# A change to a kernel

A Trainium2 kernel in raw Bass. Each change is traced through the code before it is run; then its result is given, and at the end why.

## The inputs

From the reference program:

~~~python
kernel_name = 'mk_gps_d1_gnn_r8_bf3e38'
~~~

The reference program's inputs, by name, type and shape:

~~~text
x: float32 [1250, 768]
src: int32 [21250]
dst: int32 [21250]
L0_gnn_norm_g: float32 [768]
L0_gnn_norm_b: float32 [768]
L0_gnn_W1: float32 [768, 768]
L0_gnn_a_src1: float32 [4, 192]
L0_gnn_a_dst1: float32 [4, 192]
L0_gnn_b1: float32 [768]
L0_gnn_W2: float32 [768, 192]
L0_gnn_a_src2: float32 [2, 96]
L0_gnn_a_dst2: float32 [2, 96]
L0_gnn_b2: float32 [192]
L0_gnn_Wu: float32 [960, 768]
L0_gnn_bu: float32 [768]
L0_mix_qkv_w: float32 [768, 2304]
L0_mix_qkv_b: float32 [2304]
L0_mix_proj_w: float32 [768, 768]
L0_mix_proj_b: float32 [768]
L0_mix_fc1_w: float32 [768, 3072]
L0_mix_fc1_b: float32 [3072]
L0_mix_fc2_w: float32 [3072, 768]
L0_mix_fc2_b: float32 [768]
L0_mix_ln1_w: float32 [768]
L0_mix_ln1_b: float32 [768]
L0_mix_ln2_w: float32 [768]
L0_mix_ln2_b: float32 [768]
L0_ffn_router_w: float32 [4, 768]
L0_ffn_router_b: float32 [4]
L0_ffn_w1: float32 [4, 768, 1536]
L0_ffn_b1: float32 [4, 1536]
L0_ffn_w2: float32 [4, 1536, 768]
L0_ffn_b2: float32 [4, 768]
L0_ffn_ln_g: float32 [768]
L0_ffn_ln_b: float32 [768]
~~~

## The kernel

This version passes the check below. Parts that the changes do not touch are left out, as marked.

~~~python
from contextlib import ExitStack
import concourse.bass as bass
from concourse import mybir
N = 1250
D = 768
TP = 125
NT = N // TP
CH = 418
NCH = 3
NS = CH * NCH
CHUNKS = ((0, 418), (418, 416), (834, 416))
P = 128
KT = D // P
HD2 = D // 2
# ... lines 15 to 25 left out
GK = 4
# ... lines 27 to 41 left out
        self.eng, self.sem, self.n = eng, sem, 0
    def link(self, ins):
        ins.then_inc(self.sem, 1)
        self.n = self.n + 1
        self.eng.wait_ge(self.sem, self.n)
# ... lines 47 to 57 left out
PG_WU, PG_W1, PG_W2, PG_WB, PG_KV, PG_Q, PG_PJ, PG_MLP = 0, 6, 12, 14, 16, 28, 34, 40
NRAW = 3
# ... lines 60 to 67 left out
def page_landed(i):
    return 16 * sum(page_loads(p) for p in range(i % NRAW, i + 1, NRAW))
ALL_GROUPS = MLP_GROUPS + TOPK * EXP_GROUPS
JOBS = GK * NCH
STEPS1, STEPS = NT * H1, NT * (H1 + H2)
QJOBS = NCH * KT
# ... lines 74 to 76 left out
def up_order(group):
    if group == 0:
        return [(b, c) for c in range(NCH) for b in range(GK - 1)] + [(GK - 1, c) for c in range(NCH)]
    return [(b, c) for b in range(GK) for c in range(NCH)]
def up_last(u):
    group, b = divmod(u, GK)
    return JOBS * group + max(n for n, (b_, c) in enumerate(up_order(group)) if b_ == b) + 1
# ... lines 84 to 93 stand in the diff
    return 2, (i - STEPS1) // H2, (i - STEPS1) % H2
def every(i, first, per, job):
    if i >= first and (i - first) % per == 0 and (i - first) // per < NT:
        job((i - first) // per)
def gps_layer(nc, A, out):
    ctx = ExitStack()
    with ctx:
        sems = {}
        kept = {}
        def follow(kind, *parts):
            before = 0
            for name, n in parts:
                kept[name] = (kind, before)
                before += n
        follow("pe_once", ("v_tr", 1), ("e_tr", 1), ("e_bb", 1), ("e_row", 1), ("r_log", 1), ("r_gb", 1))
        follow("pe_rows", ("x_tr", NT), ("wt_mm", NT), ("g_mm", NT), ("kv_mm", 2 * NT), ("qg_mm", QJOBS), ("pj_mm", NT))
        follow("pe_side", ("c0_mm", KT), ("ssb_mm", NT), ("ssb2_mm", NT), ("xm_tr", NT), ("l_tr", NT), ("y_tr", NT))
        follow("pe_sums", ("e_acc", NT), ("at_o", STEPS), ("kvp", 2 * NT))
        follow("pe_back", ("at_tr", 3 * STEPS), ("q_ap", QJOBS))
        follow("pe_out", ("o1_tr", NT), ("o2_tr", NT))
        follow("pe_layer", ("h2_mm", NT), ("wb_mm", NT))
        follow("dve_once", ("e_f", 2), ("e_cmm", 2), ("e_ec", 1), ("e_bc", 1), ("bnd", 1), ("ln_v", 1), ("ln_r", 1), ("sn", 2), ("kvf", 2),
               ("r_pool", 1), ("r_idx", 1), ("r_d", 1), ("r_gates", 1), ("f_last", 1))
        follow("dve_rows", ("wt_ev", NT), ("g_ev", NT), ("h2_ev", NT), ("xg_ev", NT), ("kv_ev", 2 * NT), ("l_x1", NT), ("b2_add", 2 * NT), ("f_m", NT))
        for k in ("st", "ag", "rc", "sd", "rs", "xh"):
            follow(f"norm_{k}", (f"l_{k}", NT), (f"y_{k}", NT), (f"f_{k}", NT))
        def sem(name):
            name = kept.get(name, (name, 0))[0]
            if name not in sems:
                sems[name] = ctx.enter_context(nc.semaphore(name))
            return sems[name]
        def at(name, value):
            return sem(name), value + kept.get(name, (name, 0))[1]
        def sb(name, shape, dt, stack=ctx):
            return stack.enter_context(nc.sbuf_tensor(name, shape, dt))
# ... lines 129 to 131 left out
        wt_d = dram("wt_d", (NT, TP, D), fp32)
# ... lines 133 to 135 left out
        x_t = A["x"].rearrange("(i t) d -> i t d", t=TP)
# ... lines 137 to 142 left out
        mv = sb("mv", [TP, NT, 2], fp32)
        st = sb("st", [TP, NT, 2, 6], fp32)
        ve = sb("ve", [TP, 4, NT], fp32)
        rs = sb("rs", [TP, 3, NT], fp32)
        nm = sb("nm", [TP, NT], fp32)
        S = sb("S", [TP, NT, 8], fp32)
# ... lines 149 to 164 left out
        raw = [sb(f"raw{q}", [P, D], fp32) for q in range(NRAW)]
# ... lines 166 to 187 left out
        RX = area([("X_hi", [P, KT, N], f32r), ("X_lo", [P, KT, N], f32r)],
# ... lines 189 to 197 left out
        RT = area([("TOK", [TP, NT, D], fp32)],
# ... lines 199 to 204 left out
        RM = area([("iota", [TP, NS], fp16), ("D1z", [TP, TP], fp16), ("identb", [TP, TP], bf16), ("Zs", [TP, 2 * CH + TP], bf16)]
# ... lines 206 to 219 left out
        RW = area(pages("wu", range(KT)),
# ... lines 221 to 223 left out
        RE = area([("bbc", [P, KT, TP], fp32), ("c0", [TP, D], fp32), ("a1", [TP, 2, D], fp32), ("bu", [TP, D], fp32),
                   ("xu0", [TP, D], fp32), ("xu1", [TP, D], fp32), ("fx", [P, KT, TP], fp32)],
                  [("c0_", [P, KT, TP], fp32), ("c0__", [TP, D], fp32), ("a1_", [TP, 2, D], fp32), ("dg0", [TP, H1, TP], fp32),
                   ("dg1", [TP, H1, TP], fp32), ("pr", [TP, 8, C1], fp32)],
                  [("a2", [TP, 4, C2], fp32), ("w2c0", [P, 4, 2 * C1], f32r), ("w2c1", [P, 2, 2 * C1], f32r)]
                  + [(f"wb_{h}{k}", [C2, D], f32r) for k in range(H2) for h in ("hi", "lo")] + [("rr1", [TP, N], fp32)],
# ... lines 230 to 236 left out
        X_hi, X_lo, TOK, G, TK = RX["X_hi"], RX["X_lo"], RT["TOK"], RT["G"], RT["TK"]
        def page_list(area_, tag, n=KT):
            return [(area_[f"{tag}_hi{k}"], area_[f"{tag}_lo{k}"]) for k in range(n)]
        wu, w1, wq, wp, dw = (page_list(*a) for a in ((RW, "wu"), (RM, "w1"), (RM, "wq"), (RW, "wp"), (RW, "dw", GK)))
# ... lines 241 to 247 left out
        X = [(X_hi[:, k, :], X_lo[:, k, :]) for k in range(KT)]
        pa = ctx.enter_context(nc.psum_tensor("pa", [P, 4, 512], fp32))
        pb = ctx.enter_context(nc.psum_tensor("pb", [P, 4, 512], fp32))
        def wide(t, s):
            return t[0:TP, 2 * s:2 * s + 2, 0:HD2]
        def w2(ap):
            return ap.rearrange("p (c n) -> p c n", c=2)
        def vcol(name, k, parts=P):
            if isinstance(k, int):
                return V[0:parts, VC[name] + k:VC[name] + k + 1]
            return V[0:parts, ds(k + VC[name], 1)]
        def sums(i):
            return (pa[:, 3, :], pb[:, 0 if i < STEPS1 else 3, :])[i % 2]
        def apply_banks(r):
            return ((pb[:, 2, :], pb[:, 3, :]), (pa[:, 0, :], pa[:, 3, :]))[r % 2]
        def project_slot(t):
# ... lines 264 to 269 stand in the diff
            return (bank4 if m < 4 else bank2)[0:parts, (m % 4) * n:(m % 4 + 1) * n]
        block = ctx.enter_context(nc.Block())
        @block.sync
        def _(sp):
            vst = RM["t0_0"]
            for v, name in enumerate(("src", "dst")):
                sp.dma_start(RM["ei"][:, v, :], A[name].rearrange("(r e) -> r e", e=EPAIR)).then_inc(sem("e_in"), 16)
            r = 0
            for name, k in VROWS:
                sp.dma_start(vst[r:r + k, 0:P], A[name][0:k * P].rearrange("(r p) -> r p", p=P)).then_inc(sem("v_in"), 16)
                r += k
            r = 0
            for name, k in VROWS2:
# ... lines 283 to 324 stand in the diff
                page_load(i, (raw[i % NRAW][:, 0:n * C1].rearrange("p (k n) -> p k n", n=C1), w2s[:, 4 * k:4 * k + n, :]))
            for k in range(H2):
                i = PG_WB + k
                page_load(i, (raw[i % NRAW][0:C2, :], A["gnn_Wu"][D + k * C2:D + (k + 1) * C2, :]))
            def count_loads(L):
# ... lines 330 to 334 left out
            def kv_load(g, k):
                i = kv_page(g, k)
                rows = A["mix_qkv_w"].rearrange("(k p) n -> k p n", p=P)[k]
                page_load(i, (raw[i % NRAW][:, 0:HD2], rows[:, D + g * HD2:D + (g + 1) * HD2]),
                          (raw[i % NRAW][:, HD2:D], rows[:, 2 * D + g * HD2:2 * D + (g + 1) * HD2]))
            sp.wait_ge(*at("g_mm", NT))
# ... lines 341 to 345 left out
            for v, name in enumerate(("gnn_a_src2", "gnn_a_dst2")):
                sp.dma_start(RE["a2"][:, 2 * v:2 * v + 2, :].rearrange("p h c -> p (h c)"),
                             A[name].rearrange("h c -> (h c)").partition_broadcast(TP)).then_inc(sem("a2_in"), 16)
# ... lines 349 to 353 left out
            for s in range(2):
                sp.wait_ge(*at(f"wt_out{s}", 16 * NT // 2))
            for t in range(2):
                sp.dma_start(RX[f"xw{t}"][:], wt_d[t]).then_inc(sem(f"xw_in{t}"), 16)
            for t in range(-3, NT):
# ... lines 359 to 364 left out
                if t + 2 < NT:
                    sp.wait_ge(*at(f"xg_out{t % 2}", 16 * (t // 2 + 1)))
                    sp.dma_start(RX[f"xw{t % 2}"][:], wt_d[t + 2]).then_inc(sem(f"xw_in{t % 2}"), 16)
            for g in range(2):
                for v in range(2):
                    o = (1 + v) * D + g * HD2
                    sp.dma_start(RT[f"kvb{g}"][:, v, :], A["mix_qkv_b"][o:o + HD2].partition_broadcast(TP)).then_inc(sem("kvb_in"), 16)
# ... lines 372 to 392 left out
            sp.wait_ge(*at("qg_mm", QJOBS))
            sp.dma_start(RM["pb_row"][:], A["mix_proj_b"].partition_broadcast(TP)).then_inc(sem("pb_in"), 16)
# ... lines 395 to 416 left out
            for e in range(TOPK):
                ei_ = sp.value_load(rti[0:1, e:e + 1], min_val=0, max_val=EXP - 1)
                for g in range(EXP_GROUPS):
                    G_ = MLP_GROUPS + EXP_GROUPS * e + g
                    for b in range(GK):
                        src = w1e[:, ds(ei_, 1), :, (GK * g + b) * P:(GK * g + b + 1) * P]
# ... lines 423 to 426 left out
                    if e == TOPK - 1 and g == 1:
                        for v, name in enumerate(("ffn_ln_g", "ffn_ln_b")):
                            sp.wait_ge(*at("b2_add", NT * (v + 1)))
                            sp.dma_start(RW[f"b2r{v}"][:], A[name].partition_broadcast(TP)).then_inc(sem("gb_in"), 16)
                    for k in range(GK):
                        src = w2e[:, ds(ei_, 1), GK * g + k:GK * g + k + 1, :]
# ... lines 433 to 446 left out
        def _(pe):
            def token_tile(slot, t, blocks, weights, pages_=None):
                cols = columns(t)
                for k, ((xh_, xl_), (wh_, wl_)) in enumerate(zip(blocks, weights)):
                    if pages_ is not None and t == 0:
                        pe.wait_ge(*at("bw_split", pages_[k] + 1))
                    for n, (x_, w_) in enumerate(((xh_, wh_), (xh_, wl_), (xl_, wh_))):
                        for c in range(2):
                            last = nc.tensor.matmul(slot[:, c, :], x_[:, cols], w_[:, c * HD2:(c + 1) * HD2],
                                                    start=(k == 0 and n == 0), stop=(k == len(blocks) - 1 and n == 2))
                return last
            def six_transposes(bank4, bank2, src):
                for m in range(KT):
                    last = nc.tensor.transpose(six(bank4, bank2, m), src[:, m * P:(m + 1) * P], ident[0:TP, 0:TP])
                return last
# ... lines 462 to 476 left out
            for k in range(2):
                last = nc.tensor.matmul(pb[0:NT, 2, k * P:k * P + NEP], RM["cmm"][:, k, :], ident[0:NEP, 0:NEP], start=True, stop=True)
            last.then_inc(sem("e_bb"), 1)
            pe.wait_ge(*at("e_bc", 1))
            nc.tensor.matmul(pb[0:1, 3, 0:NT], RM["bc"][:, 0:1], ident[0:NT, 0:NT], start=True, stop=True)
# ... lines 482 to 494 stand in the diff
                    nc.tensor.matmul(acc[0:TP, c, 0:CH], RM["identb"][:], RM["Zs"][:, o:o + CH], start=True, stop=False)
                with pe.Fori(0, loops) as p:
                    for q in range(RING):
                        pe.wait_ge(*at(f"oh{q}", p + before + 1))
                        for c in range(NCH):
                            last = nc.tensor.matmul(acc[0:TP, c, 0:CH], RM[f"D1h{q}"][:], RM[f"S1h{q}"][:, c * CH:(c + 1) * CH],
                                                    start=False, stop=False)
                        last.then_inc(sem(f"oh_used{q}"), 1)
                for c in range(NCH):
                    last = nc.tensor.matmul(acc[0:TP, c, 0:CH], RM["D1z"][:], RM["iota"][:, 0:CH], start=False, stop=True)
                last.then_inc(sem("e_acc"), 1)
            def x_transposes(u):
# ... lines 507 to 547 stand in the diff
            spread(NT - 1)
            def weights_back(i):
                pe.wait_ge(*at("at_ex", i + 1))
                for q, (a, b) in enumerate(GROUPS):
                    if i:
                        pe.wait_ge(*at("at_ev" if q else "at_e0", 2 * (i - 1) + q if q else i))
                    for j in range(a, b):
                        last = nc.tensor.transpose(pa[0:TP, q, (j - a) * TP:(j - a + 1) * TP], sm[i % 3][:, columns(j)], ident[0:TP, 0:TP])
# ... lines 556 to 568 left out
            def out1_back(t):
# ... lines 570 to 572 left out
                six_transposes(pb[:, 2, :], pb[:, 3, :], RX[f"out1_{t % 2}"][:]).then_inc(sem("o1_tr"), 1)
            def second_layer(t):
                pe.wait_ge(*at("o1_lo", t + 1))
                pe.wait_ge(*at("bw_split", PG_W2 + 2))
# ... lines 577 to 594 left out
            def out2_wu(t):
                pe.wait_ge(*at("o2_lo", t + 1))
                pe.wait_ge(*at("bw_split", PG_WB + H2))
# ... lines 598 to 625 left out
            def mix_back(t):
# ... lines 627 to 629 left out
                six_transposes(pa[:, 1, :], pa[:, 2, :], RT[f"xs{t % 2}"][:]).then_inc(sem("xm_tr"), 1)
# ... lines 631 to 641 left out
            for n in range(2 * NT):
# ... lines 643 to 647 left out
                token_tile(wide(pb, n % 2), t, X, kvw[g], [kv_page(g, k) for k in range(KT)]).then_inc(sem("kv_mm"), 1)
# ... lines 649 to 652 left out
            def q_job(r):
# ... lines 654 to 657 left out
                for kk in range(KT):
                    if r == 0:
                        pe.wait_ge(*at("bw_split", PG_Q + kk + 1))
# ... lines 661 to 664 left out
                last.then_inc(sem("qg_mm"), 1)
# ... lines 666 to 706 left out
            def project(t):
                pe.wait_ge(*at("att", KT * (chunk_of(t) + 1)))
                if t == 0:
                    pe.wait_ge(*at("q_e", QJOBS))
                if t == 1:
                    pe.wait_ge(*at("z_ok", NCH))
                if t >= 2:
                    pe.wait_ge(*at("l_x1", t - 1))
                token_tile(project_slot(t), t, X, wp, [PG_PJ + k for k in range(KT)]).then_inc(sem("pj_mm"), 1)
            def tile_back(t):
                pe.wait_ge(*at("l_xh", t + 1))
                if t < 2:
                    pe.wait_ge(*at("att", QJOBS - 1 + t))
                else:
                    pe.wait_ge(*at("l_ev", t - 1))
                six_transposes(*apply_banks(t), RM[f"xl{t % 2}"]).then_inc(sem("l_tr"), 1)
# ... lines 723 to 732 left out
            def up_job(group, b, c, j):
                o, n = CHUNKS[c]
                wh_, wl_ = uw[(GK * group + b) % 3]
                pe.wait_ge(*at("bw_split", up_page(group, b) + 1))
# ... lines 737 to 743 left out
            def down_job(group, t):
# ... lines 745 to 747 left out
                pe.wait_ge(*at("h_lo", JOBS * group + JOBS - NCH + chunk_of(t) + 1))
# ... lines 749 to 792 left out
            nc.tensor.matmul(pa[:, 0, 8:8 + TOPK], ones_row[:], rt[0:1, 20:20 + TOPK], start=True, stop=True).then_inc(sem("r_gb"), 1)
# ... lines 794 to 799 left out
        def _(pool):
# ... lines 801 to 842 left out
            def split(i, hi, lo, src):
                pool.wait_ge(*at(f"bw_in{i % NRAW}", page_landed(i)))
                ch.link(g_.tensor_copy(hi, src))
                g_.tensor_tensor(lo, src, hi.bitcast(fp32), ALU.subtract).then_inc(sem("bw_split"), 1)
            def split_page(i, pair):
                split(i, pair[0][:], pair[1][:], raw[i % NRAW][:])
            for k in range(3):
                split_page(PG_WU + k, wu[k])
            pool.wait_ge(*at("bu_in", 32))
            g_.tensor_tensor(RE["bu"][:], RE["bu"][:], RE["xu1"][:], ALU.add).then_inc(sem("bu_ok"), 1)
            pool.wait_ge(*at("v_cp", 1))
# ... lines 854 to 883 stand in the diff
            pool.wait_ge(*at("g_mm", NT))
            g_.memset(RX["G2"][:, :, :, C2:C2 + 1], 1.0).then_inc(sem("g2_one"), 1)
            pool.wait_ge(*at("g_s", NT))
            pool.wait_ge(*at("ssb_mm", NT))
            for k in range(2):
                i, n = PG_W2 + k, (4, 2)[k]
                w = RE[f"w2c{k}"]
                split(i, w[:, :, 0:C1], w[:, :, C1:2 * C1], raw[i % NRAW][:, 0:n * C1].rearrange("p (k n) -> p k n", n=C1))
            for k in range(H2):
                i = PG_WB + k
                split(i, wbp[k][0][:], wbp[k][1][:], raw[i % NRAW][0:C2, :])
            for k in range(KT):
                split_page(kv_page(0, k), kvw[0][k])
# ... lines 897 to 900 left out
            for t in range(NT):
                xs = RT[f"xs{t % 2}"]
                pool.wait_ge(*at(f"xs_in{t % 2}", 16 * (t // 2 + 1)))
                g_.tensor_scalar(xs[:], xs[:], rs[:, 2, t:t + 1], None, ALU.mult).then_inc(sem("xs_sc"), 1)
# ... lines 905 to 908 left out
            pool.wait_ge(*at("kv_mm", NT))
# ... lines 910 to 922 left out
            g_.tensor_tensor(RE["n_lo"][:], KVf[:, :, 0:P], RE["n_hi"][:].bitcast(fp32), ALU.subtract).then_inc(sem("mats"), 1)
            pool.wait_ge(*at("kv_mm", 2 * NT))
# ... lines 925 to 938 left out
            def tile_bias(t):
                pool.wait_ge(*at(f"l_in{t % 3}", 32 * (t // 3 + 1)))
                g_.tensor_tensor(RM[f"xn{t % 3}"][:], RM[f"xn{t % 3}"][:], RM["pb_row"][:], ALU.add).then_inc(sem("l_pre"), 1)
# ... lines 942 to 944 left out
            pool.wait_ge(*at("att", QJOBS))
# ... lines 946 to 951 left out
            pool.wait_ge(*at("pj_mm", NT))
# ... lines 953 to 965 left out
            for t in range(NT):
                pool.wait_ge(*at(f"X2_in{t}", 16))
                g_.tensor_tensor(X2[:, t, :], X2[:, t, :], bt[:], ALU.add).then_inc(sem("f_x2"), 1)
            for t in range(NT - 1):
                pool.wait_ge(*at("f_x2", t + 1))
                pool.wait_ge(*at("f_m", t + 1))
                g_.tensor_tensor(TK[:, t, :], TK[:, t, :], X2[:, t, :], ALU.add).then_inc(sem("f_o"), 1)
        @block.scalar
        def _(act):
            A_ = nc.scalar.activation
            act.wait_ge(*at("v_tr", 1))
            A_(V[:, 0:NV1], pb[:, 0, 0:NV1], ACT.Copy)
# ... lines 978 to 1016 stand in the diff
                   scale=-NEG).then_inc(sem("ssb_ev"), 1)
            for t in range(NT):
                act.wait_ge(*at("g_s", t + 1))
                if t >= 2:
                    act.wait_ge(*at("ssb_mm", t - 1))
                for h in range(H1):
                    last = A_(RE[f"dg{t % 2}"][:, h, :], ident[0:TP, 0:TP], ACT.Identity, scale=S[:, t, h:h + 1])
# ... lines 1024 to 1030 left out
            def above(i):
# ... lines 1032 to 1034 left out
                src = RW["ssb"][:, h, :] if layer == 1 else RX["ssb2"][:, h, :]
                A_(rr[i % 2][:], src, ACT.Relu, scale=-(1 - NEG) / NEG, bias=s_dst(i)).then_inc(sem("at_r"), 1)
            def least_above(i):
                j = i % 4
                act.wait_ge(*at("at_mn", i + 1))
                A_(nb[:, 4 + j:5 + j], mx[:, j:j + 1], ACT.Relu, scale=-(1 - NEG) / NEG, bias=s_dst(i)).then_inc(sem("at_r1"), 1)
            def minus_max(i):
                j = i % 4
                act.wait_ge(*at("at_r1", i + 1))
                A_(nb[:, j:j + 1], nb[:, 4 + j:5 + j], ACT.Identity, scale=-1.0, bias=mx[:, j:j + 1]).then_inc(sem("at_nb"), 1)
            def weights(i):
# ... lines 1046 to 1048 left out
                A_(sm[i % 3][:], sm[i % 3][:], ACT.Exp, bias=nb[:, j:j + 1]).then_inc(sem("at_ex"), 1)
            def back_out(i):
# ... lines 1051 to 1053 left out
                A_(RX[f"PT{i % 2}"][:, 0:4 * TP], pa[0:TP, 0, 0:4 * TP], ACT.Copy).then_inc(sem("at_e0"), 1)
            def divided(i):
# ... lines 1056 to 1061 left out
                dst = RX[f"out{layer}_{t % 2}"][:, h * n:(h + 1) * n]
                A_(dst, sums(i)[0:TP, 0:n], ACT.Identity, scale=rden[:, j:j + 1]).then_inc(sem("at_n"), 1)
# ... lines 1064 to 1070 left out
            def h2_out(t):
                act.wait_ge(*at("h2_mm", t + 1))
                A_(RX["G2"][:, t, :, 0:C2], pb[0:TP, 1, C1:2 * C1].rearrange("p (g n) -> p g n", g=H2), ACT.Copy).then_inc(sem("h2_lo"), 1)
# ... lines 1074 to 1136 left out
            def x_out(t):
                act.wait_ge(*at("xm_tr", t + 1))
                if t >= 2:
                    act.wait_ge(*at("xm_lo", t - 1))
                for m in range(KT):
                    last = A_(RT[f"ft{t % 2}"][:, m, :], six(pa[:, 1, :], pa[:, 2, :], m), ACT.Identity,
                              scale=vcol("mix_ln1_w", m), bias=vcol("mix_ln1_b", m))
                last.then_inc(sem("xm_ev"), 1)
            x_out(0)
            x_out(1)
            for n in range(2 * NT):
# ... lines 1148 to 1150 left out
                A_(kx[:], kx[:], ACT.Relu).then_inc(sem("k_act"), 1)
                if n + 2 < NT:
                    x_out(n + 2)
            def q_parts(r):
                m, w = r % KT, CHUNKS[r // KT][1]
                act.wait_ge(*at("qg_mm", r + 1))
# ... lines 1157 to 1159 left out
                A_(RE[f"qr{r % 2}"][:, 0:w], pb[:, r % 2, 0:w], ACT.Relu, bias=vcol("mix_qkv_b", m)).then_inc(sem("q_e"), 1)
            def z_out(r):
# ... lines 1162 to 1165 left out
                A_(RE[f"zb{r % 2}"][:, 0:w], apply_banks(r)[1][:, 0:w], ACT.Copy).then_inc(sem("z_cp"), 1)
# ... lines 1167 to 1172 left out
            def root(tag, t, name):
                act.wait_ge(*at(f"{tag}_ag", t + 1))
                A_(ve[:, 3, t:t + 1], mv[:, t, 1:2], ACT.Sqrt, bias=eps[name]).then_inc(sem(f"{tag}_sd"), 1)
            def normal(tag, t, out_, in_):
                act.wait_ge(*at(f"{tag}_rs", t + 1))
                A_(out_, in_, ACT.Identity, scale=rs[:, 0, t:t + 1], bias=nm[:, t:t + 1]).then_inc(sem(f"{tag}_xh"), 1)
# ... lines 1179 to 1228 left out
            A_(rt[0:1, 17:18], rt[0:1, 16:17], ACT.Exp).then_inc(sem("r_e"), 1)
# ... lines 1230 to 1246 left out
        def _(dve):
# ... lines 1248 to 1276 left out
            v.tensor_scalar(bc[:, 2:3], bc[:, 5:6], -8388608.0, None, ALU.add).then_inc(sem("e_bc"), 1)
# ... lines 1278 to 1280 left out
            def one_hots(t):
                p0 = dve.value_load(bnd[0:1, t:t + 1], min_val=0, max_val=NEP - 1)
                loops = dve.value_load(bnd[0:1, NT + t:NT + t + 1], min_val=1, max_val=EW // 2)
                before = dve.value_load(bnd[0:1, 2 * NT + t:2 * NT + t + 1], min_val=0, max_val=NT * EW // 2)
                with dve.Fori(0, loops) as p:
                    for q in range(RING):
                        first = 2 * p + p0 + q // 2
                        dve.wait_ge(*at(f"oh_used{q}", p + before + 1))
                        v.tensor_scalar(RM[f"D1h{q}"][:], RM["iota"][:, columns(t)],
# ... lines 1290 to 1330 stand in the diff
            dve.wait_ge(*at("xn_out", 16 * NT))
            for t in range(NT):
# ... lines 1333 to 1339 stand in the diff
                    dve.wait_ge(*at("a1_in", 32))
                    for s in range(2):
                        dve.wait_ge(*at(f"wt_out{s}", 16 * NT // 2))
                dve.wait_ge(*at("g_ev", t + 1))
                for k in range(2):
                    for h in range(H1):
                        last = v.scalar_tensor_tensor(out=RE["pr"][:, 4 * k + h, :], in0=G[:, t, h, 0:C1], scalar=1.0,
                                                      in1=RE["a1"][:, k, h * C1:(h + 1) * C1], op0=ALU.mult, op1=ALU.mult,
# ... lines 1348 to 1350 left out
            v.tensor_scalar(Sp[:], S[:, :, 4:8], 1 - NEG, None, ALU.mult).then_inc(sem("sn"), 1)
            def masked(i):
# ... lines 1353 to 1358 left out
                src = RW["ssb"][:, h, :] if layer == 1 else RX["ssb2"][:, h, :]
                v.tensor_tensor_reduce(out=sm[i % 3][:], in0=src, in1=RX[f"md{L % 2}"][:], scale=1.0, scalar=3e38,
                                       op0=ALU.add, op1=ALU.min, accum_out=mx[:, i % 4:i % 4 + 1]).then_inc(sem("at_mn"), 1)
# ... lines 1362 to 1366 left out
            def back_out(i):
                if i >= 2:
                    dve.wait_ge(*at("at_o", i - 1))
                for q, (a, b) in enumerate(GROUPS):
                    if q:
                        dve.wait_ge(*at("at_tr", 3 * i + q + 1))
                        v.tensor_copy(RX[f"PT{i % 2}"][:, a * TP:b * TP], pa[0:TP, q, 0:(b - a) * TP]).then_inc(sem("at_ev"), 1)
# ... lines 1374 to 1385 left out
            def scores2(t):
                rows = RX["G2"][:, t, :, 0:C2]
                dve.wait_ge(*at("h2_lo", t + 1))
                v.tensor_tensor(rows, pb[0:TP, 1, 0:C1].rearrange("p (g n) -> p g n", g=H2), rows, ALU.add).then_inc(sem("h2_ev"), 1)
# ... lines 1390 to 1404 left out
            def graph_out(t):
# ... lines 1406 to 1408 left out
                v.tensor_tensor(w2(xw[:]), pb[0:TP, 0:2, 0:HD2], w2(xw[:]), ALU.add).then_inc(sem("xg_ev"), 1)
# ... lines 1410 to 1425 left out
            v.tensor_scalar(S2p[:], S2[:, :, 2:4], 1 - NEG, None, ALU.mult).then_inc(sem("sn"), 1)
# ... lines 1427 to 1441 left out
            def split_tile(t, ft, ready, done):
# ... lines 1443 to 1445 left out
                v.tensor_tensor(X_lo[:, :, cols], ft, X_hi[:, :, cols].bitcast(fp32), ALU.subtract).then_inc(sem(done), 1)
# ... lines 1447 to 1452 left out
            for n in range(2 * NT):
# ... lines 1454 to 1456 left out
                dve.wait_ge(*at("kv_mm", n + 1))
# ... lines 1458 to 1460 left out
                v.tensor_tensor(vt[:, :, 0:P], pb[0:TP, 2 * s + 1, 0:HD2].rearrange("p (m n) -> p m n", n=P),
                                RT[f"kvb{g}"][:, 1, :].rearrange("p (m n) -> p m n", n=P), ALU.add).then_inc(sem("kv_ev"), 1)
# ... lines 1463 to 1465 left out
                v.scalar_tensor_tensor(out=kt[:], in0=ke[:], scalar=1.0, in1=kx[:], op0=ALU.min, op1=ALU.add).then_inc(sem("k_ok"), 1)
                if n == NT:
                    dve.wait_ge(*at("kvp", NT))
                    v.tensor_copy(RT["KVf"][:, 0:3, :], pa[:, 3, 0:3 * (P + 2)].rearrange("p (m n) -> p m n", m=3)).then_inc(sem("kvf"), 1)
            dve.wait_ge(*at("kvp", 2 * NT))
            v.tensor_copy(RT["KVf"][:, 3:6, :], pa[:, 0, 0:3 * (P + 2)].rearrange("p (m n) -> p m n", m=3)).then_inc(sem("kvf"), 1)
            def queries(r):
# ... lines 1473 to 1480 left out
                v.tensor_tensor(ql, qe, qh.bitcast(fp32), ALU.subtract).then_inc(sem("q_lo"), 1)
            def denominators(c):
# ... lines 1483 to 1489 left out
                v.tensor_tensor(zl, zr, zh.bitcast(fp32), ALU.subtract).then_inc(sem("z_ok"), 1)
            def attended(r):
# ... lines 1492 to 1497 left out
                v.tensor_tensor(X_lo[:, m, o:o + w], at_, X_hi[:, m, o:o + w].bitcast(fp32), ALU.subtract).then_inc(sem("att"), 1)
# ... lines 1499 to 1508 left out
            def moments(tag, t, src):
# ... lines 1510 to 1513 left out
                v.bn_aggr(mv[:, t, :], st[:, t, :, :].rearrange("p k b -> p (k b)")).then_inc(sem(f"{tag}_ag"), 1)
            def scales(tag, t):
                dve.wait_ge(*at(f"{tag}_sd", t + 1))
                v.reciprocal(rs[:, 0, t:t + 1], ve[:, 3, t:t + 1]).then_inc(sem(f"{tag}_rc"), 1)
                dve.wait_ge(*at(f"{tag}_rc", t + 1))
                v.scalar_tensor_tensor(out=nm[:, t:t + 1], in0=mv[:, t, 0:1], scalar=-1.0, in1=rs[:, 0, t:t + 1],
                                       op0=ALU.mult, op1=ALU.mult).then_inc(sem(f"{tag}_rs"), 1)
            def residual(t):
                dve.wait_ge(*at("l_xh", t + 1))
                v.tensor_tensor(TK[:, t, :], TK[:, t, :], RM[f"xg{t % 3}"][:], ALU.add).then_inc(sem("l_tok"), 1)
            for t in range(NT):
                dve.wait_ge(*at("pj_mm", t + 1))
                dve.wait_ge(*at("l_pre", t + 1))
                v.tensor_tensor(w2(TK[:, t, :]), project_slot(t), w2(RM[f"xn{t % 3}"][:]), ALU.add).then_inc(sem("l_x1"), 1)
# ... lines 1528 to 1543 left out
            def hidden(group, mish=None, hook=lambda n: None):
                for n, (b, c) in enumerate(up_order(group)):
# ... lines 1546 to 1559 left out
                    v.tensor_tensor(hb_lo[b][:, o:o + w], z, hb_hi[b][:, o:o + w].bitcast(fp32), ALU.subtract).then_inc(sem("h_lo"), 1)
# ... lines 1561 to 1592 left out
            v.tensor_scalar(pooled[:], pooled[:], 1.0 / N, None, ALU.mult).then_inc(sem("r_pool"), 1)
# ... lines 1594 to 1599 left out
            v.tensor_tensor(rt[0:1, 16:17], rt[0:1, 9:10], rt[0:1, 8:9], ALU.subtract).then_inc(sem("r_d"), 1)
# ... lines 1601 to 1603 left out
            v.tensor_tensor(rt[0:1, 21:22], rt[0:1, 20:21], rt[0:1, 17:18], ALU.mult).then_inc(sem("r_gates"), 1)
# ... lines 1605 to 1608 left out
            def out_bias(e):
                row = RW[f"b2r{e}"]
                def add(n):
                    if n == 1:
                        dve.wait_ge(*at("b2_in", 16 * (e + 1)))
                    if 2 <= n < 2 + NT:
# ... lines 1615 to 1617 left out
                        v.scalar_tensor_tensor(out=TK[:, t, :], in0=row[:], scalar=gate[0:TP, e:e + 1], in1=TK[:, t, :],
                                               op0=ALU.mult, op1=ALU.add).then_inc(sem("b2_add"), 1)
# ... lines 1620 to 1636 left out
            def gained(t):
# ... lines 1638 to 1640 left out
                v.tensor_tensor(TK[:, t, :], TK[:, t, :], RW["b2r0"][:], ALU.mult).then_inc(sem("f_m"), 1)
# ... lines 1642 to 1672 left out
~~~

## The check

Each version is built for the chip and then run in the instruction-level simulator with its race detector on. The run must end, and the outputs must be finite and agree with the reference within bounds. A version can fail by a data race, a semaphore race, a deadlock, NaN or inf, wrong values, a read of memory that it has not written, or a refusal by the build. The simulator fills memory that was never written with NaN and refuses most reads of bytes that still belong to an earlier tile. The race detector takes semaphore waits and drains, with what follows from them, as order. Queue order serves between TensorE's matmuls and transposes, except in the row-tile case below; on another engine it does not order a compute instruction's write after an earlier compute instruction's read, whatever the distance. It also counts as data races, when nothing orders them, two engines on one PSUM bank and 32-partition quadrant, reads included; two matmuls from different row tiles of one tiling mode into one bank and quadrant; and two Pool instructions in which different Q7 cores both read or both write the same 16 partitions, the cores being counted from each operand's start partition. A wait on an engine's compute instruction covers its earlier compute instructions. Most reads of SBUF or PSUM bytes last written under another tensor's name are refused, padding included.

## Change 1, to the kernel above

~~~diff
--- before.py
+++ after.py
@@ -84,10 +84,11 @@
 def chunk_of(t):
     last = (t + 1) * TP - 1
     return max(c for c, (a, n) in enumerate(CHUNKS) if a <= last)
+XFIRST = 3
 def x_tiles(t):
-    return {3: (0,), 4: (1, 2), 5: (3, 4), 6: (5, 6), 7: (7, 8), 8: (9,)}.get(t, ())
+    return (t - XFIRST,) if t >= XFIRST else ()
 def ln_tiles(t):
-    return {0: (0, 1, 2, 3), 1: (4, 5, 6, 7), 2: (8, 9)}.get(t, ())
+    return {1: (0, 1, 2, 3), 2: (4, 5, 6, 7), 3: (8, 9)}.get(t, ())
 def step_of(i):
     if i < STEPS1:
         return 1, i // H1, i % H1
@@ -264,6 +265,10 @@
             return (pb[0:TP, 0:2, 0:HD2], pa[0:TP, 1:3, 0:HD2])[t % 2]
         def q_slot(r):
             return (r - QLAST + 2) % QRING
+        def edge_sums(t):
+            return pb if t in (1, XFIRST) else pa
+        def graph_slot(u):
+            return wide(pa if u >= NT - XFIRST - 1 and (u - NT + XFIRST) % 2 else pb, 0)
         def columns(t):
             return slice(t * TP, (t + 1) * TP)
         def six(bank4, bank2, m, parts=P, n=TP):
@@ -283,42 +288,53 @@
                 sp.dma_start(vst[r:r + k, P:2 * P], A[name].rearrange("e (r p) -> (e r) p", p=P)).then_inc(sem("v_in"), 16)
                 r += k
             sp.dma_start(vst[0:2, 2 * P:2 * P + C2], A["gnn_b2"].rearrange("(r p) -> r p", p=C2)).then_inc(sem("v_in"), 16)
-            for t in range(NT):
-                sp.dma_start(TOK[:, t, :], x_t[t]).then_inc(sem(f"x_in{t % 2}"), 16)
+            def rows_page(i, W, k, c=0):
+                page_load(i, (raw[i % NRAW][:], W.rearrange("(k p) n -> k p n", p=P)[k, :, c:c + D]))
+            def page_load(i, *srcs):
+                if i >= NRAW:
+                    sp.wait_ge(*at("bw_split", i - NRAW + 1))
+                for dst, src in srcs:
+                    sp.dma_start(dst, src).then_inc(sem(f"bw_in{i % NRAW}"), 16)
+            for n in range(3):
+                for t in ln_tiles(n + 1):
+                    sp.dma_start(TOK[:, t, :], x_t[t]).then_inc(sem(f"x_in{n}"), 16)
+                if n == 0:
+                    for k in range(3):
+                        rows_page(PG_WU + k, A["gnn_Wu"][0:D, :], k)
             sp.dma_start(rb[:], A["ffn_router_b"].rearrange("(a n) -> a n", a=1)).then_inc(sem("rb_in"), 16)
             sp.dma_start(RE["bu"][:], A["gnn_bu"].partition_broadcast(TP)).then_inc(sem("bu_in"), 16)
             sp.dma_start(RE["xu1"][:], A["mix_fc2_b"].partition_broadcast(TP)).then_inc(sem("bu_in"), 16)
             sp.dma_start(RE["a1"][:, 0, :], A["gnn_a_src1"].rearrange("h c -> (h c)").partition_broadcast(TP)).then_inc(sem("a1_in"), 16)
             sp.dma_start(RE["a1"][:, 1, :], A["gnn_a_dst1"].rearrange("h c -> (h c)").partition_broadcast(TP)).then_inc(sem("a1_in"), 16)
-            def page_load(i, *srcs):
-                if i >= NRAW:
-                    sp.wait_ge(*at("bw_split", i - NRAW + 1))
-                for dst, src in srcs:
-                    sp.dma_start(dst, src).then_inc(sem(f"bw_in{i % NRAW}"), 16)
-            def rows_page(i, W, k, c=0):
-                page_load(i, (raw[i % NRAW][:], W.rearrange("(k p) n -> k p n", p=P)[k, :, c:c + D]))
-            for k in range(3):
-                rows_page(PG_WU + k, A["gnn_Wu"][0:D, :], k)
-            for t in range(NT):
-                for u in ln_tiles(t):
+            def graph_tile(u):
+                sp.wait_ge(*at("wt_ev", u + 1))
+                sp.dma_start(wt_d[u], RE[f"xu{u % 2}"][:]).then_inc(sem(f"wt_out{u % 2}"), 16)
+                if u + 2 < NT:
+                    sp.wait_ge(*at(f"wt_out{u % 2}", 16 * (u // 2 + 1)))
+                    sp.dma_start(RE[f"xu{u % 2}"][:], x_t[u + 2]).then_inc(sem(f"xu_in{u % 2}"), 16)
+            for t in range(NT):
+                if t >= XFIRST + 2:
+                    graph_tile(t - XFIRST - 2)
+                for u in ln_tiles(t - 1):
                     sp.wait_ge(*at("ln_xn", u + 1))
                     sp.dma_start(xn_d[u], TOK[:, u, :]).then_inc(sem("xn_out"), 16)
                 sp.wait_ge(*at("e_md", t + 1))
                 sp.dma_start(md_d[t], RM[f"mds{t % 2}"][:]).then_inc(sem(f"md_out{t % 2}"), 16)
-                if 3 <= t < 6:
-                    rows_page(PG_WU + t, A["gnn_Wu"][0:D, :], t)
-                if t == 4:
+                if t == 0:
+                    for k in range(3, KT):
+                        rows_page(PG_WU + k, A["gnn_Wu"][0:D, :], k)
+                if t == XFIRST + 1:
+                    for k in range(3):
+                        rows_page(PG_W1 + k, A["gnn_W1"], k)
+                if t == 2:
                     sp.wait_ge(*at("bu_ok", 1))
                     sp.dma_start(RE["xu0"][:], x_t[0]).then_inc(sem("xu_in0"), 16)
                     sp.dma_start(RE["xu1"][:], x_t[1]).then_inc(sem("xu_in1"), 16)
-            for t in range(NT):
-                if t < KT:
-                    rows_page(PG_W1 + t, A["gnn_W1"], t)
-                sp.wait_ge(*at("wt_ev", t + 1))
-                sp.dma_start(wt_d[t], RE[f"xu{t % 2}"][:]).then_inc(sem(f"wt_out{t % 2}"), 16)
-                if t + 2 < NT:
-                    sp.wait_ge(*at(f"wt_out{t % 2}", 16 * (t // 2 + 1)))
-                    sp.dma_start(RE[f"xu{t % 2}"][:], x_t[t + 2]).then_inc(sem(f"xu_in{t % 2}"), 16)
+            for u in range(NT - XFIRST - 2, NT):
+                graph_tile(u)
+                if u >= NT - 3:
+                    k = u - (NT - 3) + 3
+                    rows_page(PG_W1 + k, A["gnn_W1"], k)
             w2s = A["gnn_W2"].rearrange("(k p) n -> p k n", p=P)
             for k in range(2):
                 i, n = PG_W2 + k, (4, 2)[k]
@@ -482,13 +498,13 @@
             nc.tensor.matmul(pb[0:1, 3, 16:16 + NT], RM["bc"][:, 2:3], ident[0:NT, 0:NT], start=True, stop=True)
             nc.tensor.matmul(pb[0:1, 3, 32:32 + NT], RM["bc"][:, 2:3], tri[:], start=True, stop=True).then_inc(sem("e_row"), 1)
             def edge_counts(t):
-                acc = (pa, pb)[t % 2]
+                acc = edge_sums(t)
                 loops = pe.value_load(bnd[0:1, NT + t:NT + t + 1], min_val=1, max_val=EW // 2)
                 before = pe.value_load(bnd[0:1, 2 * NT + t:2 * NT + t + 1], min_val=0, max_val=NT * EW // 2)
                 if t == 1:
                     pe.wait_ge(*at("v_cp", 1))
                 if t >= 2:
-                    pe.wait_ge(*at("e_sb", t - 1))
+                    pe.wait_ge(*at("e_sb", t - 1 if t <= XFIRST + 1 else t))
                 for c in range(NCH):
                     o = CH - (t * TP - c * CH)
                     o = o if 0 <= o <= CH + TP else 0
@@ -507,41 +523,58 @@
                 pe.wait_ge(*at("ln_xn", u + 1))
                 if u:
                     pe.wait_ge(*at("x_ev", u))
-                six_transposes(pa[:, 3, :], pb[:, 3, :], TOK[:, u, :]).then_inc(sem("x_tr"), 1)
+                else:
+                    pe.wait_ge(*at("e_sb", XFIRST + 1))
+                six_transposes(pb[:, 3, :], pb[:, 2, :], TOK[:, u, :]).then_inc(sem("x_tr"), 1)
+            def graph_product(u):
+                pe.wait_ge(*at("x_lo", u + 1))
+                if u == NT - XFIRST - 1:
+                    pe.wait_ge(*at("e_sb", NT))
+                if u:
+                    pe.wait_ge(*at("wt_ev", u if u < NT - XFIRST - 1 else u - 1))
+                token_tile(graph_slot(u), u, X, wu, [PG_WU + k for k in range(KT)]).then_inc(sem("wt_mm"), 1)
+            def constant_row(k):
+                i = PG_W1 + k
+                pe.wait_ge(*at("bbc", 1))
+                pe.wait_ge(*at(f"bw_in{i % NRAW}", page_landed(i)))
+                for c in range(2):
+                    last = nc.tensor.matmul(pa[0:TP, 2 + c, 0:HD2], RE["bbc"][:, k, :], raw[i % NRAW][:, c * HD2:(c + 1) * HD2],
+                                            start=(k == 0), stop=(k == KT - 1))
+                last.then_inc(sem("c0_mm"), 1)
             pe.wait_ge(*at("bnd", 1))
             pe.wait_ge(*at("c_const", 4))
             for t in range(NT):
                 edge_counts(t)
                 for u in x_tiles(t):
                     x_transposes(u)
-            pe.wait_ge(*at("x_ev", NT))
-            pe.wait_ge(*at("e_sb", NT))
-            for t in range(NT):
-                pe.wait_ge(*at("x_lo", t + 1))
-                if t >= 2:
-                    pe.wait_ge(*at("wt_ev", t - 1))
-                token_tile(wide(pb, t % 2), t, X, wu, [PG_WU + k for k in range(KT)]).then_inc(sem("wt_mm"), 1)
-                if 2 <= t < 2 + KT:
-                    k = t - 2
-                    i = PG_W1 + k
-                    pe.wait_ge(*at("bbc", 1))
-                    pe.wait_ge(*at(f"bw_in{i % NRAW}", page_landed(i)))
-                    for c in range(2):
-                        last = nc.tensor.matmul(pa[0:TP, c, 0:HD2], RE["bbc"][:, k, :], raw[i % NRAW][:, c * HD2:(c + 1) * HD2],
-                                                start=(k == 0), stop=(k == KT - 1))
-                    last.then_inc(sem("c0_mm"), 1)
+                    if u:
+                        graph_product(u - 1)
+            for u in range(NT - XFIRST, NT):
+                x_transposes(u)
+                if u == NT - XFIRST:
+                    pe.wait_ge(*at("e_sb", NT))
+                    for k in range(3):
+                        constant_row(k)
+                graph_product(u - 1)
+            constant_row(3)
+            graph_product(NT - 1)
+            constant_row(4)
+            constant_row(5)
             def spread(t):
                 pe.wait_ge(*at("dg", t + 1))
                 if t >= 3:
                     pe.wait_ge(*at("ssb_ev", t - 2))
                 nc.tensor.matmul(pa[0:TP, t % 3, 0:H1 * TP], ones[0:TP, :], RE[f"dg{t % 2}"][:].rearrange("p h n -> p (h n)"),
                                  start=True, stop=True).then_inc(sem("ssb_mm"), 1)
-            pe.wait_ge(*at("c0_ev", 1))
-            for t in range(NT):
-                pe.wait_ge(*at("wt_ev", min(NT, NT - 1 + t)))
+            pe.wait_ge(*at("x_ev", NT))
+            for t in range(NT):
+                if t == 1:
+                    pe.wait_ge(*at("wt_ev", NT))
                 if t >= 2:
                     pe.wait_ge(*at("g_ev", t - 1))
-                token_tile(wide(pb, t % 2), t, X, w1, [PG_W1 + k for k in range(KT)]).then_inc(sem("g_mm"), 1)
+                if t == 2:
+                    pe.wait_ge(*at("c0_ev", 1))
+                token_tile(wide(pb, (t + 1) % 2), t, X, w1, [PG_W1 + k for k in range(KT)]).then_inc(sem("g_mm"), 1)
                 if t >= 2:
                     spread(t - 2)
             spread(NT - 2)
@@ -854,30 +887,29 @@
             for k in range(KT):
                 last = g_.tensor_scalar(RE["bbc"][:, k, :], ones[:], vcol("gnn_norm_b", k), None, ALU.mult)
             last.then_inc(sem("bbc"), 1)
+            def x_low(u):
+                pool.wait_ge(*at("x_ev", u + 1))
+                g_.tensor_tensor(X_lo[:, :, columns(u)], RE["fx"][:], X_hi[:, :, columns(u)].bitcast(fp32), ALU.subtract
+                                 ).then_inc(sem("x_lo"), 1)
             for t in range(NT):
                 t0 = RM[f"t0_{t % 2}"]
                 mds = RM[f"mds{t % 2}"]
+                for u in x_tiles(t):
+                    x_low(u)
                 pool.wait_ge(*at("e_ln", t + 1))
                 g_.tensor_tensor(mds[:], mds[:], t0[:, 0:N], ALU.subtract).then_inc(sem("e_md"), 1)
-                for u in x_tiles(t):
-                    pool.wait_ge(*at("x_ev", u + 1))
-                    g_.tensor_tensor(X_lo[:, :, columns(u)], RE["fx"][:], X_hi[:, :, columns(u)].bitcast(fp32), ALU.subtract
-                                     ).then_inc(sem("x_lo"), 1)
-                if 4 <= t < 7:
-                    split_page(PG_WU + t - 1, wu[t - 1])
+                if 1 <= t < 4:
+                    split_page(PG_WU + t + 2, wu[t + 2])
             for s in range(2):
                 pool.wait_ge(*at(f"md_out{s}", 16 * NT // 2))
-            for t in range(NT):
-                xu = RE[f"xu{t % 2}"]
-                pool.wait_ge(*at(f"xu_in{t % 2}", 16 * (t // 2 + 1)))
-                g_.tensor_tensor(xu[:], xu[:], RE["bu"][:], ALU.add).then_inc(sem("xu_ok"), 1)
-                if 2 <= t < 2 + KT:
-                    k = t - 2
-                    i = PG_W1 + k
-                    src = raw[i % NRAW]
-                    pool.wait_ge(*at("c0_mm", k + 1))
-                    ch.link(g_.tensor_scalar(src[:], src[:], vcol("gnn_norm_g", k), None, ALU.mult))
-                    split_page(i, w1[k])
+            for k in range(KT):
+                if k < XFIRST:
+                    x_low(NT - XFIRST + k)
+                i = PG_W1 + k
+                src = raw[i % NRAW]
+                pool.wait_ge(*at("c0_mm", k + 1))
+                ch.link(g_.tensor_scalar(src[:], src[:], vcol("gnn_norm_g", k), None, ALU.mult))
+                split_page(i, w1[k])
             pool.wait_ge(*at("x_tr", NT))
             pool.wait_ge(*at("xn_out", 16 * NT))
             g_.memset(G[:, :, :, C1:C1 + 1], 1.0).then_inc(sem("g_one"), 1)
@@ -978,39 +1010,44 @@
             A_(V[:, NV1:NV1 + NV2], pb[:, 0, P:P + NV2], ACT.Copy)
             A_(V[0:C2, VC["gnn_b2"]:VC["gnn_b2"] + 2], pb[0:C2, 0, 2 * P:2 * P + 2], ACT.Copy).then_inc(sem("v_cp"), 1)
             eps = {name: V[0:TP, VC[name]:VC[name] + 1] for name in ("eps5", "eps8")}
-            for t in range(NT):
+            def x_out(u):
+                act.wait_ge(*at("x_tr", u + 1))
+                for n, dst in enumerate((X_hi[:, :, columns(u)], RE["fx"][:])):
+                    if n and u:
+                        act.wait_ge(*at("x_lo", u))
+                    A_(dst[:, 0:4, :], pb[:, 3, 0:4 * TP].rearrange("p (m n) -> p m n", m=4), ACT.Copy)
+                    last = A_(dst[:, 4:6, :], pb[:, 2, 0:2 * TP].rearrange("p (m n) -> p m n", m=2), ACT.Copy)
+                last.then_inc(sem("x_ev"), 1)
+            for t in range(NT):
+                tiles = ln_tiles(t - 1)
+                if tiles:
+                    a, b = tiles[0], tiles[-1] + 1
+                    act.wait_ge(*at("ln_ag", b))
+                    A_(ve[:, 0, a:b], mv[:, a:b, 1], ACT.Sqrt, bias=eps["eps5"]).then_inc(sem("ln_sd"), 1)
+                if t == 5:
+                    act.wait_ge(*at("ln_v", 1))
+                    A_(ve[:, 2, :], ve[:, 1, :], ACT.Sqrt, bias=eps["eps5"])
+                    A_(ve[:, 3, :], ve[:, 1, :], ACT.Sqrt, bias=eps["eps8"]).then_inc(sem("ln_sd"), 1)
                 t0, mds = RM[f"t0_{t % 2}"], RM[f"mds{t % 2}"]
                 act.wait_ge(*at("e_acc", t + 1))
                 if t >= 2:
                     act.wait_ge(*at("e_md", t - 1))
-                A_(t0[:].rearrange("p (c n) -> p c n", c=NCH), (pa, pb)[t % 2][0:TP, 0:NCH, 0:CH], ACT.Copy).then_inc(sem("e_sb"), 1)
+                A_(t0[:].rearrange("p (c n) -> p c n", c=NCH), edge_sums(t)[0:TP, 0:NCH, 0:CH], ACT.Copy).then_inc(sem("e_sb"), 1)
+                for u in x_tiles(t):
+                    x_out(u)
                 act.wait_ge(*at("e_sb", t + 1))
                 if t >= 2:
                     act.wait_ge(*at(f"md_out{t % 2}", 16 * (t // 2)))
                 A_(mds[:], t0[:, 0:N], ACT.Relu, scale=-BIG, bias=V[0:TP, VC["big"]:VC["big"] + 1])
                 A_(t0[:, 0:N], t0[:, 0:N], ACT.Ln, bias=V[0:TP, VC["tiny"]:VC["tiny"] + 1]).then_inc(sem("e_ln"), 1)
-                tiles = ln_tiles(t)
                 if tiles:
-                    a, b = tiles[0], tiles[-1] + 1
-                    act.wait_ge(*at("ln_ag", b))
-                    A_(ve[:, 0, a:b], mv[:, a:b, 1], ACT.Sqrt, bias=eps["eps5"]).then_inc(sem("ln_sd"), 1)
-                    act.wait_ge(*at("ln_rs", t + 1))
+                    act.wait_ge(*at("ln_rs", t - 1))
                     for u in tiles:
                         A_(TOK[:, u, :], TOK[:, u, :], ACT.Identity, scale=rs[:, 0, u:u + 1], bias=nm[:, u:u + 1]).then_inc(sem("ln_xn"), 1)
-                if t == 3:
-                    act.wait_ge(*at("ln_v", 1))
-                    A_(ve[:, 2, :], ve[:, 1, :], ACT.Sqrt, bias=eps["eps5"])
-                    A_(ve[:, 3, :], ve[:, 1, :], ACT.Sqrt, bias=eps["eps8"]).then_inc(sem("ln_sd"), 1)
-                for u in x_tiles(t):
-                    act.wait_ge(*at("x_tr", u + 1))
-                    if u:
-                        act.wait_ge(*at("x_lo", u))
-                    for dst in (X_hi[:, :, columns(u)], RE["fx"][:]):
-                        A_(dst[:, 0:4, :], pa[:, 3, 0:4 * TP].rearrange("p (m n) -> p m n", m=4), ACT.Copy)
-                        last = A_(dst[:, 4:6, :], pb[:, 3, 0:2 * TP].rearrange("p (m n) -> p m n", m=2), ACT.Copy)
-                    last.then_inc(sem("x_ev"), 1)
+            for u in range(NT - XFIRST, NT):
+                x_out(u)
             act.wait_ge(*at("c0_mm", KT))
-            A_(w2(RE["c0"][:]), pa[0:TP, 0:2, 0:HD2], ACT.Copy).then_inc(sem("c0_ev"), 1)
+            A_(w2(RE["c0"][:]), pa[0:TP, 2:4, 0:HD2], ACT.Copy).then_inc(sem("c0_ev"), 1)
             def scores_out(t):
                 act.wait_ge(*at("ssb_mm", t + 1))
                 A_(RW["ssb"][:, :, columns(t)], pa[0:TP, t % 3, 0:H1 * TP].rearrange("p (h n) -> p h n", h=H1), ACT.Copy,
@@ -1290,41 +1327,47 @@
                                         ec[:, ds(first + (2 + q % 2) * EW, 1)], None, ALU.is_equal)
                         v.tensor_scalar(RM[f"S1h{q}"][:], RM["iota"][:], ec[:, ds(first + (q % 2) * EW, 1)], None, ALU.is_equal
                                         ).then_inc(sem(f"oh{q}"), 1)
+            def token_moments(t):
+                for u in ln_tiles(t):
+                    for k in range(2):
+                        last = v.bn_stats(st[:, u, k, :], TOK[:, u, k * HD2:(k + 1) * HD2])
+                ch.link(last)
+                for u in ln_tiles(t):
+                    v.bn_aggr(mv[:, u, :], st[:, u, :, :].rearrange("p k b -> p (k b)")).then_inc(sem("ln_ag"), 1)
             def token_norms(t):
                 tiles = ln_tiles(t)
                 a, b = tiles[0], tiles[-1] + 1
-                for u in tiles:
-                    for k in range(2):
-                        last = v.bn_stats(st[:, u, k, :], TOK[:, u, k * HD2:(k + 1) * HD2])
-                ch.link(last)
-                for u in tiles:
-                    v.bn_aggr(mv[:, u, :], st[:, u, :, :].rearrange("p k b -> p (k b)")).then_inc(sem("ln_ag"), 1)
                 dve.wait_ge(*at("ln_ag", b))
-                dve.wait_ge(*at("ln_sd", t + 1))
+                dve.wait_ge(*at("ln_sd", t))
                 ch.link(v.reciprocal(rs[:, 0, a:b], ve[:, 0, a:b]))
                 v.scalar_tensor_tensor(out=nm[:, a:b], in0=mv[:, a:b, 0], scalar=-1.0, in1=rs[:, 0, a:b],
                                        op0=ALU.mult, op1=ALU.mult).then_inc(sem("ln_rs"), 1)
+            def graph_rows(u):
+                xu = RE[f"xu{u % 2}"]
+                dve.wait_ge(*at(f"xu_in{u % 2}", 16 * (u // 2 + 1)))
+                ch.link(v.tensor_tensor(xu[:], xu[:], RE["bu"][:], ALU.add))
+                dve.wait_ge(*at("wt_mm", u + 1))
+                v.tensor_tensor(w2(xu[:]), graph_slot(u), w2(xu[:]), ALU.add).then_inc(sem("wt_ev"), 1)
             dve.wait_ge(*at("bnd", 1))
             dve.wait_ge(*at("e_ec", 1))
             dve.wait_ge(*at("c_const", 4))
             for t in range(NT):
                 one_hots(t)
+                if ln_tiles(t - 1):
+                    token_norms(t - 1)
                 if ln_tiles(t):
-                    if t == 0:
-                        for s in range(2):
-                            dve.wait_ge(*at(f"x_in{s}", 16 * NT // 2))
-                    token_norms(t)
-                if t == 2:
+                    dve.wait_ge(*at(f"x_in{t - 1}", 16 * len(ln_tiles(t))))
+                    token_moments(t)
+                if t == 4:
                     ch.link(v.tensor_tensor(ve[:, 1, :], mv[:, :, 1], rs[:, 0, :], ALU.mult))
                     v.tensor_tensor(ve[:, 1, :], ve[:, 1, :], rs[:, 0, :], ALU.mult).then_inc(sem("ln_v"), 1)
-                if t == 3:
+                if t == 5:
                     dve.wait_ge(*at("ln_sd", 4))
                     v.reciprocal(rs[:, 1:3, :], ve[:, 2:4, :]).then_inc(sem("ln_r"), 1)
-            for t in range(NT):
-                xu = RE[f"xu{t % 2}"]
-                dve.wait_ge(*at("wt_mm", t + 1))
-                dve.wait_ge(*at("xu_ok", t + 1))
-                v.tensor_tensor(w2(xu[:]), wide(pb, t % 2), w2(xu[:]), ALU.add).then_inc(sem("wt_ev"), 1)
+                if t >= XFIRST + 2:
+                    graph_rows(t - XFIRST - 2)
+            for u in range(NT - XFIRST - 2, NT):
+                graph_rows(u)
             dve.wait_ge(*at("ln_r", 1))
             dve.wait_ge(*at("c0_ev", 1))
             dve.wait_ge(*at("x_tr", NT))
@@ -1333,7 +1376,7 @@
                 dve.wait_ge(*at("g_mm", t + 1))
                 for c in range(2):
                     last = v.scalar_tensor_tensor(out=G[:, t, 2 * c:2 * c + 2, 0:C1],
-                                                  in0=pb[0:TP, 2 * (t % 2) + c, 0:HD2].rearrange("p (h n) -> p h n", h=2), scalar=rs[:, 1, t:t + 1],
+                                                  in0=pb[0:TP, 2 * ((t + 1) % 2) + c, 0:HD2].rearrange("p (h n) -> p h n", h=2), scalar=rs[:, 1, t:t + 1],
                                                   in1=RE["c0"][:, c * HD2:(c + 1) * HD2].rearrange("p (h n) -> p h n", h=2), op0=ALU.mult, op1=ALU.add)
                 last.then_inc(sem("g_ev"), 1)
                 if t == 0:
~~~

### Trace

1. The diff, hunk by hunk.
- `x_tiles` gives one tile per trip from t=3; `ln_tiles` moves to trips 1 to 3.
- `edge_sums` puts edge sums in pb for t=1 and 3, otherwise in pa. `graph_slot` uses pb banks 0-1, or pa banks 0-1 for u=6 and u=8.
- sync: `x_in0..2` replace two semaphores, the raw pages move, and `graph_tile` runs inside the edge loop.
- PE: `e_sb` waits change; the transposes use pb banks 3 and 2; `graph_product` and `constant_row` (pa banks 2-3) interleave with `x_transposes`; the g_mm slots swap.
- Pool: `x_low` moves, `xu_ok` goes, and the W1 splits move.
- ACT: `x_out`, the square roots and the c0 banks change.
- DVE: moments and norms are split, and `graph_rows` is interleaved. The last hunk swaps the g_ev slots.

2. Edge sums. Could a trip overwrite sums not yet copied out? The wait is `t - 1 if t <= XFIRST + 1 else t`. Trip 2 (pa) waits e_sb 1, trip 3 (pb) waits 2, trip 4 (pa) waits 3, trip 5 (pa after pa) waits 5 and trip 9 waits 9. Each covers the previous user of the same tensor. `x_transposes(0)` waits `e_sb` 4, so pb bank 2 is free. This closes.

3. Layer norm. DVE at t=1 waits `x_in0` >= 64, at t=2 `x_in1` >= 64 and at t=3 `x_in2` >= 32, matching 4, 4 and 2 loads. ACT at t=2, 3 and 4 raises `ln_sd` to 1, 2 and 3, and at t=5 to 4. `token_norms(1)` in DVE trip 2 waits `ln_sd` 1, and ACT trip 2 then waits `ln_rs` 1. `ln_xn` reaches 4, 8 and 10. `ve[:, 1, :]` is formed after a linked reciprocal. The counts agree.

4. Raw pages. Pages 3 to 5 load at sync t=0 and are split in Pool trips 1 to 3. Pages 6 to 8 load at t=4, needing `bw_split` 4, 5 and 6. Page 9 needs split 7, which follows `c0_mm` 1. The order of the splits stays ascending, so this closes.

5. Graph slots. u=6 (pa) waits e_sb 10; u=7 (pb) waits wt_ev 6; u=8 (pa) waits wt_ev 7; u=9 (pb) waits wt_ev 8. The constant rows use pa banks 2-3, away from banks 0-1. g_mm t=0 goes to pb banks 2-3 after `x_ev` 10, and t=1 to pb banks 0-1 after `wt_ev` 10. Buffer reuse by intended values is sound.

6. `bu` without `xu_ok`. DVE waits `xu_in`, whose load sync issues after `bu_ok`, so Pool's sum is ordered before the DVE read. `ch.link` orders the two in-place adds. This closes.

7. Do the named values reach the engines as the numbers used above? `at` adds an offset from `kept`, filled by `follow`. The unchanged line reads `follow("pe_rows", ("x_tr", NT), ("wt_mm", NT), ("g_mm", NT), ...`. So `x_tr` and `wt_mm` are one semaphore, with offsets 0 and 10: `at("wt_mm", 1)` is pe_rows >= 11. That is right only if ten transposes are counted before the first graph product. The old PE code did exactly that, with all `x_transposes` in the edge loop and the products afterwards. The new code interleaves them.

8. Counting pe_rows on PE.
- Trip 3: `x_transposes(0)`, count 1.
- Trip 4: `x_transposes(1)`, count 2; `graph_product(0)` has no wt_ev wait, count 3.
- Trip 5: `x_transposes(2)`, count 4; then `graph_product(1)` executes `pe.wait_ge(*at("wt_ev", u if u < NT - XFIRST - 1 else u - 1))`, which is wt_ev >= 1.

`wt_ev` heads `dve_rows`, so its offset is 0 and the value is plainly 1. It comes from `graph_rows(0)` in DVE trip 5, after `dve.wait_ge(*at("wt_mm", u + 1))`, which is pe_rows >= 11.

9. Can anything else raise pe_rows to 11? The names in that semaphore are x_tr, wt_mm, g_mm, kv_mm, qg_mm and pj_mm, all incremented by PE instructions in program order. PE stands at `graph_product(1)` with count 4. DVE stands at 11 and raises no wt_ev. Sync stands in `graph_tile(0)` on `wt_ev` 1. No other engine increments wt_ev in the printed code. The cycle is closed on every schedule.

10. An earlier symptom of the same fault: ACT's `x_out(2)` waits `x_tr` 3. Count 3 is reached by `graph_product(0)`, so the wait no longer covers `x_transposes(2)`, count 4. ACT trip 5 first waits `e_acc` 6 and copies 3 x 418 columns, while PE runs six transposes into pb banks 3 and 2. Nothing printed orders that read after those writes, so a data race may be reported. The engines are independent, and the Trainium skill's PSUM page wants semaphores by bank. Whether it is reported before the stall depends on how a wait already passed by a higher count is treated.

11. Other shared counters. `pe_side` takes all six `c0_mm` before the first `ssb_mm`, because `spread` follows the constant rows. `dve_rows` takes all ten wt_ev before g_ev. `dve_once` keeps bnd, ln_v, ln_r. Only pe_rows is broken.

12. Forecast: the cycle of step 9 (PE on wt_ev 1, DVE on pe_rows 11 with count 4) is certain. The unordered bank read of step 10 is the rival, slightly earlier in time but less sure to be the reported result. A hang is the expected first failure.

Verdict before the run: it deadlocks (chance of passing: 2 in 100).

### Result

The version failed with a data race.

~~~text
PsumBankConflict: PSUM bank conflict (core 0): Activation READ(pb) and the earlier PE WRITE(pb) both use PSUM bank 7, partitions 0-31, and nothing orders them: the earlier instruction is PE instruction #460 and engine Activation is only synchronized with PE instructions through #456.
Prior Instruction I-1251 :  PE Matmult out=[dt.float32@pb_set+1911:[[2048, 128], [1, 125]]] in=[dt.float32@ident_set:[[128, 125], [1, 125]], dt.float32@TOK_set+1920:[[7680, 125], [1, 128]]] start_tensor_calc=True stop_tensor_calc=True is_transpose=True tile_size=(128, 128) tile_position=(0, 0) 
Current Instruction I-13368 : ACT Activation wait:S[pe_rows]>=3 out=[dt.float32r@X_hi_set+250:[[7500, 128], [1250, 4], [1, 125]]] in=[dt.float32@pb_set+1536:[[2048, 128], [1, 500]], 0, 1, 0] func=ActivationFunctionType.Copy 
~~~

## Trying a fix

Step 10 found this: `x_out(2)` (`X_hi_set+250`) waits `pe_rows` >= 3, which `graph_product(0)` fills, covering PE only through #456, not transpose #460 in bank 7. Interleaving set it off. `x_tr` needs its own run of counts; `pe_once` offers one between `e_row` and `r_log`, curing steps 8-9 too.

~~~diff
--- before.py
+++ after.py
@@ -107,6 +107,6 @@
                 kept[name] = (kind, before)
                 before += n
-        follow("pe_once", ("v_tr", 1), ("e_tr", 1), ("e_bb", 1), ("e_row", 1), ("r_log", 1), ("r_gb", 1))
-        follow("pe_rows", ("x_tr", NT), ("wt_mm", NT), ("g_mm", NT), ("kv_mm", 2 * NT), ("qg_mm", QJOBS), ("pj_mm", NT))
+        follow("pe_once", ("v_tr", 1), ("e_tr", 1), ("e_bb", 1), ("e_row", 1), ("x_tr", NT), ("r_log", 1), ("r_gb", 1))
+        follow("pe_rows", ("wt_mm", NT), ("g_mm", NT), ("kv_mm", 2 * NT), ("qg_mm", QJOBS), ("pj_mm", NT))
         follow("pe_side", ("c0_mm", KT), ("ssb_mm", NT), ("ssb2_mm", NT), ("xm_tr", NT), ("l_tr", NT), ("y_tr", NT))
         follow("pe_sums", ("e_acc", NT), ("at_o", STEPS), ("kvp", 2 * NT))
~~~

All four early `pe_once` counts precede the edge loop, so `x_tr` u means 5 + u and nothing interleaves before `r_log`. `wt_mm` 1 becomes `pe_rows` 1, freeing DVE and then PE. No semaphore is added. Recounting the tail of x_lo, wt_ev, c0_mm and page waits shows no cycle. The risk is a hidden race in left-out lines, such as overlaid areas or banks of the first attention step after the swapped g_mm slots. Passing is likelier than not. Chance of passing: 82 in 100.

The patched version passed the check.

The run confirms that the shared counter was the only fault the check met; it was not run on a chip. The patch cures it, adding no wait and giving up no overlap. "covering PE only through #456" misplaces that number: #460 is transpose m = 3, so #456 is likely the last matmul of `edge_counts(5)`, behind ACT's `e_acc` wait. "`x_tr` u means 5 + u" should read 4 + u. The places of `v_tr`, `e_tr` and `r_log` rest on left-out lines.

## Why change 1 failed

Names that share one semaphore through `follow` are safe when the first name's increments complete before the next name's begin, since each wait is only a count. An increment of the next name that comes sooner spares a wait on the first name only where it is ordered after that wait or after the increments that the wait counts, and the next name's own waits must still be reachable. The increment of `graph_product(0)` is ordered after neither `x_out(2)`'s wait nor tile 2's transposes. Before the change all ten transposes preceded the first product, which protected both names.

A chip could be harmed: the Trainium skill's PSUM page says a TensorE write meeting a ScalarE read in one bank and quadrant raises an error, and the read mostly gets wrong data.

The trace in hindsight. Steps 7 to 10 found the shared counter and the very pair of accesses; step 12 ranked them wrongly. It called the bank read "less sure to be the reported result", and step 10 left open "how a wait already passed by a higher count is treated".

The printed code and check settle that. PE issues `x_transposes(2)` before it reaches the stalled wait in `graph_product(1)`, so the writes do happen. ACT's `x_out(2)` depends on nothing behind the stall, and no other printed wait before its first copy covers tile 2's transposes. The check takes only waits and drains as order, so the pair is unordered whichever runs first. The race was as certain as the hang and came earlier.

The patched version has neither fault: `x_tr` counts in `pe_once`, with no product in that semaphore, and `wt_mm` heads `pe_rows`, where all ten products come before the first `g_mm`.

To carry over. When a change interleaves two groups of instructions whose names share one semaphore through offsets, recount every wait on both names, since the earlier name's wait may be met by the later group, and the later name's wait may need counts that cannot come until it has passed. Of a race and a stall from one miscount, check whether the racing accesses both run before the stall.
